# A change to a kernel

A Trainium2 kernel in raw Bass. Each change is traced through the code before it is run; then its result is given, and at the end why.

## The inputs

From the reference program:

~~~python
kernel_name = 'mk_early_fusion_d1_tok_img768_r4_15b259'
~~~

The reference program's inputs, by name, type and shape:

~~~text
x: float32 [32, 224, 224, 3]
txt: float32 [32, 77, 192]
L0_tok_W: float32 [192, 768]
L0_tok_b: float32 [192]
L0_tok_cls_token: float32 [1, 1, 192]
L0_tok_pos_embed: float32 [1, 197, 192]
L0_attn_Wq: float32 [192, 192]
L0_attn_bq: float32 [192]
L0_attn_Wk: float32 [192, 192]
L0_attn_bk: float32 [192]
L0_attn_Wv: float32 [192, 192]
L0_attn_bv: float32 [192]
L0_attn_Wo: float32 [192, 192]
L0_attn_bo: float32 [192]
L0_ffn_Wsc: float32 [192, 4]
L0_ffn_bsc: float32 [4]
L0_ffn_W1c: float32 [4, 192, 768]
L0_ffn_b1c: float32 [4, 768]
L0_ffn_W2c: float32 [4, 768, 192]
L0_ffn_b2c: float32 [4, 192]
L0_ffn_Wsu: float32 [192, 4]
L0_ffn_bsu: float32 [4]
L0_ffn_W1u: float32 [4, 192, 768]
L0_ffn_b1u: float32 [4, 768]
L0_ffn_W2u: float32 [4, 768, 192]
L0_ffn_b2u: float32 [4, 192]
~~~

## The kernel

This version passes the check below. Parts that the changes do not touch are left out, as marked.

~~~python
from contextlib import ExitStack
import numpy as np
import concourse.bass as bass
from concourse import mybir
F32 = mybir.dt.float32
BF16 = mybir.dt.bfloat16
F32R = mybir.dt.float32r
U32 = mybir.dt.uint32
ALU = mybir.AluOpType
ACT = mybir.ActivationFunctionType
AX = mybir.AxisListType
P = 128
# ... lines 13 to 30 left out
N = B * S
# ... lines 32 to 35 left out
ROWS = 256
CT = (N + NX * (ROWS - 1)) // ROWS
UT = (N - CAP + NX * (ROWS - 1)) // ROWS
FIXED = -(-N // ROWS)
DEPTH = 4
TILES = -(-(CT + UT) // DEPTH) * DEPTH
RN = CT * ROWS
# ... lines 43 to 52 left out
KTH = CT
CONSTS = dict(valid=COLS, ids=COLS, away=COLS, seg=NX * COLS, seg9=NX * UNIT, seg96=NX * FLAT, quarter=4, rank=NX, base=2 * NX,
              kth=KTH, tile=TILES, rows=TILES, lane=1, one=2 * NX)
CWIDTH = sum(CONSTS.values())
# ... lines 57 to 66 left out
def item(lag, t):
    if isinstance(lag, str):
        if HURRIED.get(lag) == t:
# ... lines 70 to 73 left out
def ordinals(uses):
    table = {}
    for t in range(TURNS):
        for use, lag in FINAL.get(t, uses) if uses is STEADY else uses:
# ... lines 78 to 88 left out
class Routed:
    def __init__(self, sb):
# ... lines 91 to 95 left out
        self.before = sb("before", [P, P])
# ... lines 97 to 115 left out
        self.srow = sb("srow", [P, CT - FIXED], U32)
# ... lines 117 to 151 left out
def staged_by(n):
    return sum(16 * (GROUP if m % GROUP < GROUP - 1 else GROUP + 3) for m in range(n % 2, n + 1, 2))
# ... lines 154 to 181 left out
def attention(nc, block, sem, H, A, K, rows_d, sorted_d, list_d, out):
    ctx = ExitStack()
    with ctx:
# ... lines 185 to 281 left out
        later = ((w_o, "w_o"), (w_r, "w_r"), (K.before, "before"), (K.consts, "rconsts"))
# ... lines 283 to 390 left out
        def _(pe):
# ... lines 392 to 492 left out
            def rank(u):
# ... lines 494 to 496 left out
                pe.matmul(g[:, 0:n], K.before[:], mine, start=True, stop=True)
# ... lines 498 to 712 left out
        def _(pool):
# ... lines 714 to 744 left out
            def send(t, k):
                n = staging(t)
                if n is not None:
                    send_staged(pool, K, H, sorted_d, n, k)
            for t in map(Turn, range(TURNS)):
# ... lines 750 to 761 left out
                send(t.t, 0)
                if t.at is not None:
                    causal(t.at, 0)
                send(t.t, 1)
# ... lines 766 to 771 left out
                send(t.t, 2)
# ... lines 773 to 1016 left out
                        dve.wait_ge(g_filled[bank("X2t", g - 1)], nth("X2t", g - 1))
                    dve.wait_ge(rstd_ready[LN2T], g + 1)
                    scale(LN2T, 0, xn2t[:], ht[g % 4][:]).then_inc(xn2t_ready, 1)
                if t.mid is not None:
                    b = t.mid
                    dve.wait_ge(r_filled, RND["T", b] + 1)
                    rows = slice(0, JG * SLOT)
                    dve.tensor_reduce(nm[rows, 36:40], R[rows, :, 0:S], AX.X, ALU.max, negate=True).then_inc(r_emptied, 1)
                    x = nm[:, 0:36].rearrange("p (h r) -> p h r", r=3)
                    dve.wait_ge(r_emptied, 4 * b + 3)
                    dve.wait_ge(capped_read, JG * b + JG)
                    dve.tensor_tensor(x[:, :, 2], x[:, :, 1], x[:, :, 2], ALU.min).then_inc(nmax_ready, 1)
                if t.hurried and t.tail[12] == NG - 2:
                    position(t.tail[12])
                if t.tail[10] is not None:
                    g = take("RTt", t.tail[10])
                    emptied("RTt", t.tail[10], dve.tensor_copy(by_token[:, UNIT * t.tail[10] + UNIT - 1, :], g[:, 0:NE]))
                if t.tail[7] is not None:
                    if t.tail[7]:
                        dve.wait_ge(g_filled[bank("ATt", t.tail[7] - 1)], nth("ATt", t.tail[7] - 1))
                    divide("UTt", t.tail[7], 2, attt[:])
                if t.end is not None:
                    g = take("RT", t.end)
                    c = UNIT * (t.end // 4) + 2 * (t.end % 4)
                    emptied("RT", t.end, dve.tensor_copy(by_token[:, c:c + 2, :].rearrange("p c e -> p (c e)"), g[:, 0:2 * NE]))
                if t.tail[10] is not None:
                    dve.wait_ge(g_emptied[bank("RTt", t.tail[10])], nth("RTt", t.tail[10]))
                    if t.hurried:
                        dve.wait_ge(g_emptied[bank("RT", t.end)], nth("RT", t.end))
                    soften(t.tail[10])
                if t.tail[11] is not None:
                    choose(t.tail[11])
                if t.tail[12] is not None and not (t.hurried and t.tail[12] == NG - 2):
                    position(t.tail[12])
                if t.tail[12] == NG - 1:
                    pads()
                if t.t == 4 * (NG - 3) + 13:
                    early_tiles()
                if t.tail[0] is not None:
                    g = t.tail[0]
                    if g:
                        dve.wait_ge(rrt_ready, g)
                    rotate("QKt", g, 2, ropeAt[:], ropeBt[:])
                g = (t.t + 1) // 4
                if t.t % 4 == 3 and g < NG:
                    aggr(LN1T, 1, norm_tail(g))
                    scale_tail(g)
class Tile:
    def __init__(self, quad, i):
        self.quad, self.i, self.n, self.par = quad, i, quad * DEPTH + i, i % 2
        self.number = self.n if isinstance(quad, int) else None
        self.opens = self.number is None or self.number == 0
        self.closes = self.number is None or self.number == STATIC - 1
    def before(self, k):
        return Tile(self.quad, self.i - k) if self.i >= k else Tile(self.quad - 1, self.i - k + DEPTH)
    def next(self):
        return Tile(self.quad + (self.i + 1) // DEPTH, (self.i + 1) % DEPTH)
    def at_least(self, n):
        return self.number is None or self.number >= n
    def sorted(self):
        return self.number is not None and self.number < FIXED
    def both(self):
        return self.number is not None and FIXED <= self.number < CT
    def gathers(self):
        return (self.quad - len(range(self.i, FIXED, DEPTH))) * 32 + 32
    def lists(self):
        return (self.quad - len(range(self.i, FIXED, DEPTH))) * 16 + 16
    def based(self):
        return self.at_least(FIXED)
    def bases(self):
        return (self.quad - len(range(self.i, FIXED, DEPTH))) * 32 + 32
UNITS = GROUP * (NG - 1)
AHEAD = 3
# ... lines 1090 to 1099 stand in the diff
    for n in range(STATIC):
        body(Tile(n // DEPTH, n % DEPTH))
    finish(Tile(STATIC // DEPTH - 1, DEPTH - 1))
    last = load_last(eng)
    with eng.Fori(STATIC // DEPTH, TILES // DEPTH) as quad:
        with eng.If(quad < last + 1):
            for i in range(DEPTH):
                body(Tile(quad, i))
                finish(Tile(quad, i))
        with eng.Else():
            eng.nop()
def experts(nc, block, sem, H, A, K, rows_d, sorted_d, list_d, out):
    ctx = ExitStack()
    with ctx:
        def sb(name, shape, dt=F32):
            return ctx.enter_context(nc.sbuf_tensor(name, shape, dt))
        def ps(name):
            return ctx.enter_context(nc.psum_tensor(name, [P, 512], F32))
        def sems(name, n=DEPTH):
            return [sem(f"{name}{i}") for i in range(n)]
        C, eye, OH, key = K.c, K.ident, K.OH, K.key
        T = sb("T", [P, NX])
        cand = sb("cand", [P, NX])
        step = sb("step", [P, 1])
        gain = sb("gain", [P, NX])
        part = sb("part", [P, NX])
        need = sb("need", [P, NX])
        flag = sb("flag", [P, NX, COLS])
        tie = sb("tie", [P, NX, COLS])
        tie96 = sb("tie96", [P, NX, FLAT])
        run96 = sb("run96", [P, NX, FLAT])
        rk96 = sb("rk96", [P, NX, FLAT])
        mine96 = sb("mine96", [P, NX, NG, 4])
        run_ = sb("run", [P, NX, COLS])
        rk = sb("rk", [P, NX, COLS])
        posf = sb("posf", [P, COLS])
        drop = sb("drop", [P, COLS])
        wrow, lrow, counts, first = K.wrow, K.lrow, K.counts, K.first
        past = sb("late_past", [P, TILES - EARLY, 2 * NX - 1])
        moved = sb("late_moved", [P, TILES - EARLY, 2 * NX - 1])
        tex = sb("late_tex", [P, TILES - EARLY])
        rowf = sb("rowf", [P, TILES - FIXED])
        last_quad = sb("last_quad", [1, 1], U32)
        end_f = sb("end_f", [1, 1])
        quads_f = sb("quads_f", [1, TILES // DEPTH])
        turns_f = sb("turns_f", [1, CT + 1 - FIXED])
        turns = sb("turns", [1, CT + 1 - FIXED], U32)
        warm = sb("warm", [P, 1])
        L = sb("L", [P, TILES * 4])
        gid = [sb(f"gid{i}", [P, 2], U32) for i in range(2 * DEPTH)]
        sid = [sb(f"sid{i}", [P, 2], U32) for i in range(DEPTH)]
        W = [sb(f"W{i}", [P, WCOLS]) for i in range(DEPTH)]
        X = [sb(f"X{i}", [P, 2, RW]) for i in range(DEPTH)]
        late = [sb(f"late_X{i}", [P, 2, RW]) for i in range(DEPTH)]
        base = [sb(f"base_rows{i}", [P, 2, D]) for i in range(DEPTH)]
        XH = [sb(f"XH{i}", [P, 2 * ROWS], F32R) for i in range(2)]
        XL = [sb(f"XL{i}", [P, ROWS], F32R) for i in range(2)]
        Wh = [sb(f"Wh{i}", [P, 2 * FF], F32R) for i in range(2)]
        Wl = [sb(f"Wl{i}", [P, 2 * FF], F32R) for i in range(2)]
        Gl = [sb(f"Gl{i}", [P, FC, ROWS]) for i in range(2)]
        Yb = [sb(f"Yb{i}", [P, 2, D]) for i in range(DEPTH)]
        Y = [sb(f"Y{i}", [P, 2, D]) for i in range(DEPTH)]
        xt_ps, in_col, of_col = (ps(f"{x}_ps") for x in ("xt", "in_col", "of_col"))
        y_ps = [ps(f"y_ps{i}") for i in range(2)]
        h_ps = [ps(f"h_ps{i}") for i in range(3)]
        cnt_ps = in_col[:, 448:448 + NX]
        v = sem("v_steps")
        part_ready, counted = sem("part_ready"), sem("counted")
        ranks_in, ranks_out = sem("ranks_in"), sem("ranks_out")
        placed, ranked = sem("placed"), sem("ranked")
        cleared = sem("cleared")
        sorted_out, spread_out, merged = H.sorted_out, sem("spread_out"), sem("merged")
        list_in = sems("list_in")
        w_in, w2_in = sems("w_in"), sems("w2_in")
        gid_ready, sid_ready = sem("gid_ready"), sem("sid_ready")
        x_in, sorted_in = sems("rows_in"), sems("sorted_in")
        both_in = sems("both_in", CT - FIXED)
        base_in = sems("base_in")
        xt_filled, xh_ready, xt_ready = sem("xt_filled"), sem("xh_ready"), sem("xt_ready")
        wh_ready, wl_ready = sem("wh_ready"), sem("wl_ready")
        h_filled, g_ready = sem("h_filled"), sem("g_ready")
        y_filled, yb_ready, y_ready = sem("y_filled"), sem("yb_ready"), sem("y_ready")
        y_out = sems("y_out")
        apart = {e: sem(f"apart_{i}") for i, e in enumerate((nc.sync.engine, nc.gpsimd.engine))}
        def wait_apart(eng, semaphore, value):
            eng.wait_ge(semaphore, value)
            if not isinstance(value, int):
                eng.sem_inc(apart[eng.engine], 1)
        out_rows = out.rearrange("b s d -> (b s) d")
        all_rows = rows_d.rearrange("b s d -> (b s) d")
        def load_last(eng):
            if eng is not nc.vector:
                eng.wait_ge(placed, 1)
            return eng.value_load(last_quad[0:1, 0:1], min_val=STATIC // DEPTH - 1, max_val=TILES // DEPTH - 1)
        def rows(t):
            return late[t.i] if t.at_least(FIXED) else X[t.i]
        def halves(w, half):
            return w[:, 0:2 * FF].rearrange("p (c h f) -> p c h f", c=2, h=2)[:, :, half, :]
        @block.sync
        def _(sp):
            def load_w(t):
                row = sp.value_load(wrow[0:1, bass.ds(t.n, 1)], min_val=0, max_val=(2 * NX - 1) * P)
                sp.dma_start(W[t.i][:, 0:W2O], A["experts"][bass.ds(row, P), 0:W2O]).then_inc(w_in[t.i], 16)
                if t.sorted():
                    load_sorted(t)
                sp.dma_start(W[t.i][:, W2O:WCOLS], A["experts"][bass.ds(row, P), W2O:WCOLS]).then_inc(w2_in[t.i], 16)
            def load_sorted(t):
                if t.number == 0:
                    for half in range(2):
                        sp.wait_ge(sorted_out[half], 16 * GROUP * len(range(half, GROUP * (NG - 2), 2)))
                if t.number >= DEPTH:
                    sp.wait_ge(sid_ready, t.n - (DEPTH - 1))
                row = sp.value_load(lrow[0:1, bass.ds(t.n, 1)], min_val=0, max_val=NX * RN - ROWS)
                sp.dma_start(X[t.i][:], sorted_d[bass.ds(row, ROWS), :].rearrange("(p k) c -> p k c", k=2)).then_inc(sorted_in[t.i], 16)
            def load_both(n):
                row = sp.value_load(K.srow[0:1, n:n + 1], min_val=0, max_val=NX * RN)
                sp.dma_start(late[(FIXED + n) % DEPTH][:], sorted_d[bass.ds(row, ROWS), :].rearrange("(p k) c -> p k c", k=2)).then_inc(both_in[n], 16)
            def load_list(t):
                if t.at_least(FIXED + DEPTH):
                    wait_apart(sp, list_in[t.i], t.lists() - 16)
                row = sp.value_load(lrow[0:1, bass.ds(t.n, 1)], min_val=0, max_val=NX * RN)
                sp.dma_start(L[:, bass.ds(t.n * 4, 4)], list_d[bass.ds(row, ROWS), :].rearrange("(p k) c -> p (k c)", k=2)).then_inc(list_in[t.i], 16)
            def body(t):
                if t.number == 0:
                    for i in range(DEPTH):
                        load_w(Tile(0, i))
                    for n in (UNITS, UNITS + 1):
                        load_stage(sp, K, H, rows_d, n)
                if t.number == 1:
                    load_stage(sp, K, H, rows_d, UNITS + 2)
                if t.at_least(DEPTH):
                    if t.number == EARLY:
                        sp.wait_ge(placed, 1)
                        for half in range(2):
                            sp.wait_ge(sorted_out[half], 16 * GROUP * len(range(half, GROUP * NG, 2)))
                        sp.wait_ge(H.pads_out, 16 * 2 * NX)
                    if t.number is None:
                        load_list(t)
                    if t.at_least(FIXED + DEPTH):
                        wait_apart(sp, yb_ready, t.n - (DEPTH - 1))
# ... lines 1240 to 1249 stand in the diff
        @block.gpsimd
        def _(pool):
            for n in (UNITS, UNITS + 1):
                prepare(pool, K, H, n)
            for k in range(GROUP):
                send_staged(pool, K, H, sorted_d, UNITS, k)
            pool.sem_inc(gid_ready, FIXED)
            def list_ids(t):
                return L[:, bass.ds(t.n * 4, 4)].rearrange("p (k c) -> p k c", c=2)[:, :, 1]
            def list_scales(t):
                return L[:, bass.ds(t.n * 4, 4)].rearrange("p (k c) -> p k c", c=2)[:, :, 0]
            def gids(t):
                return gid[t.i if t.number is None else t.number % (2 * DEPTH)]
            def target(t):
                return gids(t) if t.at_least(CT) else sid[t.i]
            def cast(t):
                if t.number is None:
                    wait_apart(pool, y_out[t.i], t.quad * 32)
                elif t.number >= FIXED + 2 * DEPTH:
                    pool.wait_ge(x_in[t.i], Tile(t.quad - 2, t.i).gathers())
                wait_apart(pool, list_in[t.i], t.lists())
                pool.tensor_copy(gids(t)[:], list_ids(t)).then_inc(gid_ready, 1)
            def gather(t):
                if t.at_least(FIXED + DEPTH):
                    wait_apart(pool, xt_filled, t.n - (DEPTH - 1))
                if t.both():
                    pool.wait_ge(both_in[t.number - FIXED], 16)
                wait_apart(pool, gid_ready, t.n + 1)
                for k in range(2):
                    pool.indirect_dma_start(late[t.i][:, k, 0:RC], None, all_rows, bass.IndirectOffsetOnAxis(gids(t)[:, k:k + 1], 0),
                                            bounds_check=N - 1, oob_is_err=False).then_inc(x_in[t.i], 16)
            def number(t):
                if t.at_least(DEPTH):
                    wait_apart(pool, y_out[t.i], t.quad * 32)
                if t.sorted():
                    pool.wait_ge(sorted_in[t.i], t.quad * 16 + 16)
                x = rows(t)
                ids = x[:, :, RC + 1] if t.sorted() or t.both() else list_ids(t)
                if t.both():
                    pool.tensor_tensor(x[:, :, RC], x[:, :, RC], list_scales(t), ALU.add).then_inc(merged, 1)
                    pool.tensor_tensor(x[:, :, RC + 1], x[:, :, RC + 1], list_ids(t), ALU.add).then_inc(merged, 1)
                    pool.wait_ge(merged, 3 * (t.number - FIXED) + 2)
                    pool.tensor_scalar(x[:, :, RC + 1], x[:, :, RC + 1], -NOWHERE, None, ALU.add).then_inc(merged, 1)
                    pool.wait_ge(merged, 3 * (t.number - FIXED) + 3)
                pool.tensor_copy(sid[t.i][:], ids).then_inc(sid_ready, 1)
            def fetch(t):
                if t.number is not None and t.number <= CT:
                    if t.number == FIXED:
                        pool.wait_ge(placed, 1)
                        pool.wait_ge(cleared, DEPTH)
                    turned = pool.value_load(turns[0:1, t.number - FIXED:t.number - FIXED + 1], min_val=0, max_val=32)
                    for n in range(t.number - DEPTH, t.number):
                        wait_apart(pool, y_out[n % DEPTH], turned + n // DEPTH * 32)
                if t.at_least(CT):
                    wait_apart(pool, gid_ready, t.n + 1)
                else:
                    number(t)
                    wait_apart(pool, sid_ready, t.n + 1)
                if t.at_least(FIXED + DEPTH):
                    wait_apart(pool, y_ready, t.n - (DEPTH - 1))
                for k in range(2):
                    pool.indirect_dma_start(base[t.i][:, k, :], None, out_rows, bass.IndirectOffsetOnAxis(target(t)[:, k:k + 1], 0),
                                            bounds_check=N - 1, oob_is_err=False).then_inc(base_in[t.i], 16)
            def send(t):
                wait_apart(pool, y_ready, t.n + 1)
                if not t.based():
                    wait_apart(pool, sid_ready, t.n + 1)
                for k in range(2):
                    pool.indirect_dma_start(out_rows, bass.IndirectOffsetOnAxis(target(t)[:, k:k + 1], 0), Y[t.i][:, k, :],
                                            None, bounds_check=N - 1, oob_is_err=False).then_inc(y_out[t.i], 16)
            def body(t):
                if t.number == 1:
                    for k in range(GROUP):
                        send_staged(pool, K, H, sorted_d, UNITS + 1, k)
                if t.number == 2:
                    prepare(pool, K, H, UNITS + 2)
                if t.number == 3:
                    for k in range(GROUP):
                        send_staged(pool, K, H, sorted_d, UNITS + 2, k)
                if t.number is not None and DEPTH <= t.number < DEPTH + NX:
                    if t.number == DEPTH:
                        pool.wait_ge(H.pos_ready, NG + 2)
                    for half in range(2):
                        send_pad(pool, K, sorted_d, half, t.number - DEPTH, H.pads_out)
                if t.number == DEPTH:
                    for x in base:
                        pool.memset(x[:], 0.0).then_inc(cleared, 1)
                if t.number is None:
                    cast(t)
# ... lines 1339 to 1371 stand in the diff
                        send_ids(pool, K, list_d, 1, c, spread_out)
            def finish(t):
                if t.number is not None:
                    send(t.before(1))
                send(t)
                if t.number is None:
                    wait_apart(pool, y_out[t.i], t.quad * 32 + 32)
            tiles(pool, body, load_last, finish)
            for e in y_out:
                pool.wait_ge(e, STATIC // DEPTH * 32)
        @block.tensor
        def _(pe):
            def turn(t):
                if t.sorted():
                    pe.wait_ge(sorted_in[t.i], t.quad * 16 + 16)
                else:
                    pe.wait_ge(x_in[t.i], t.gathers())
                if t.at_least(1):
                    pe.wait_ge(xt_ready, t.n)
                x = rows(t)
                for k in range(2):
                    pe.transpose(xt_ps[:, k * P:(k + 1) * P], x[:, k, 0:P], eye[:])
                    mm = pe.transpose(xt_ps[:, ROWS + k * P:ROWS + (k + 1) * P], x[:, k, D - P:D], eye[:])
                mm.then_inc(xt_filled, 1)
            def up(t):
                for f in range(FC):
                    if f == 0 or f == FC // 2:
                        pe.wait_ge(wl_ready, t.n * 2 + 1 + f // (FC // 2))
                    if f == 0:
                        pe.wait_ge(xt_ready, t.n + 1)
                    if not (t.number == 0 and f < 3):
                        pe.wait_ge(g_ready, t.n * FC + (f - 2))
                    a, b = slice(f * P, (f + 1) * P), slice(FF + f * P, FF + (f + 1) * P)
                    xa, xl, xb = XH[t.par][:, 0:ROWS], XL[t.par][:], XH[t.par][:, ROWS:2 * ROWS]
                    products = ((Wh, a, xa), (Wh, a, xl), (Wl, a, xa), (Wh, b, xb), (Wl, b, xb))
                    for k, (w, cols, x) in enumerate(products):
                        mm = pe.matmul(h_ps[f % 3][:, 0:ROWS], w[t.par][:, cols], x, start=(k == 0), stop=(k == len(products) - 1))
                    mm.then_inc(h_filled, 1)
            def down(t, k):
                if k == 0:
                    pe.wait_ge(g_ready, t.n * FC + FC)
                    pe.wait_ge(w2_in[t.i], t.quad * 16 + 16)
                    if t.at_least(2):
                        pe.wait_ge(yb_ready, t.n - 1)
                for f in range(FC):
                    mm = pe.matmul(y_ps[t.par][:, k * D:(k + 1) * D], Gl[t.par][:, f, k * P:(k + 1) * P],
                                   W[t.i][:, W2O + f * D:W2O + (f + 1) * D], start=(f == 0), stop=(f == FC - 1))
                if k == 1:
                    mm.then_inc(y_filled, 1)
            def ranks(k, src, n):
                pe.wait_ge(ranks_in, k + 1)
                pe.matmul(in_col[:, 0:n], K.before[:], src, start=True, stop=True)
                pe.matmul(of_col[:, 0:n], K.ones[:], src, start=True, stop=True).then_inc(ranks_out, 1)
            def count(n):
                pe.wait_ge(part_ready, n + 1)
                pe.matmul(cnt_ps, K.ones[:], part[:], start=True, stop=True).then_inc(counted, 1)
            def body(t):
                searching = t.number is not None and t.number < SEARCH
                if t.opens:
                    turn(t)
                up(t)
                if searching:
                    count(LEAD + TESTS * t.n)
                if t.number == PLACE:
                    ranks(1, OH[:, 1].rearrange("p e c -> p (e c)"), NX * COLS)
                if not t.closes:
                    turn(t.next())
                if not t.opens:
                    down(t.before(1), 0)
                if searching:
                    count(LEAD + TESTS * t.n + 1)
                if not t.opens:
                    down(t.before(1), 1)
# ... lines 1445 to 1488 left out
        def _(dve):
# ... lines 1490 to 1539 left out
            def add_rest(t):
                if t.at_least(DEPTH):
                    dve.wait_ge(y_out[t.i], t.quad * 32)
                if t.based():
                    dve.wait_ge(base_in[t.i], t.bases())
                dve.wait_ge(yb_ready, t.n + 1)
                x = rows(t)
                for k in range(2):
                    rest = base[t.i][:, k, :] if t.based() else x[:, k, DX:RC]
                    by = x[:, k, RC:RC + 1] if t.sorted() or t.both() else L[:, bass.ds(t.n * 4 + 2 * k, 1)]
                    ins = dve.scalar_tensor_tensor(Y[t.i][:, k, :], Yb[t.i][:, k, :], by, rest, ALU.mult, ALU.add)
                ins.then_inc(y_ready, 1)
            def finish(t):
                if t.number is not None:
                    add_rest(t.before(1))
                add_bias(t)
                add_rest(t)
# ... lines 1557 to 1571 left out
                done(dve.tensor_tensor(tails96(tie96[:]), tail(tie[:]), quarter, ALU.mult))
                dve.sem_inc(ranks_in, 1)
            def drops():
                dve.wait_ge(counted, LEAD + TESTS * SEARCH + 1)
                dve.wait_ge(ranks_out, 1)
                done(dve.tensor_scalar(need[:], cnt_ps, -1.0, float(CAP), ALU.mult, ALU.add))
                n = NX * FLAT
                done(dve.tensor_tensor_scan(flat(run96[:]), C["seg96"], of_col[:, 0:n], 0.0, ALU.mult, ALU.add))
                done(dve.tensor_tensor(flat(rk96[:]), flat(run96[:]), of_col[:, 0:n], ALU.subtract))
                done(dve.tensor_tensor(flat(rk96[:]), flat(rk96[:]), in_col[:, 0:n], ALU.add))
                dve.tensor_copy(full(rk[:]), full96(rk96[:]))
                m = mine96[:].rearrange("p e g q -> p (e g) q")
                done(dve.tensor_tensor(m, tails96(rk96[:]), quarter, ALU.mult))
                done(dve.tensor_reduce(whole(rk[:])[:, :, 8], m, AX.X, ALU.add))
                done(dve.tensor_tensor(rk[:], rk[:], by_e(need[:]), ALU.is_ge))
                done(dve.tensor_tensor(rk[:], rk[:], tie[:], ALU.mult))
                done(dve.tensor_tensor(flag[:], key[:], by_e(T[:]), ALU.is_lt))
                done(dve.tensor_tensor(flag[:], flag[:], OH[:, 0], ALU.mult))
                done(dve.tensor_tensor(flag[:], flag[:], rk[:], ALU.add))
                done(dve.tensor_reduce(drop[:], over_e(flag[:]), AX.X, ALU.add))
                done(dve.tensor_tensor(OH[:, 1], OH[:, 1], by_c(drop[:]), ALU.mult))
                dve.sem_inc(ranks_in, 1)
            def unique_rows():
                dve.wait_ge(ranks_out, 2)
                n = NX * COLS
                done(dve.tensor_tensor_scan(flat(run_[:]), C["seg"], of_col[:, 0:n], 0.0, ALU.mult, ALU.add))
                done(dve.tensor_tensor(flat(rk[:]), flat(run_[:]), of_col[:, 0:n], ALU.subtract))
                done(dve.tensor_tensor(flat(rk[:]), flat(rk[:]), in_col[:, 0:n], ALU.add))
                done(dve.tensor_tensor(rk[:], rk[:], by_e(C["base"][:, NX:2 * NX]), ALU.add))
                done(dve.tensor_tensor(rk[:], rk[:], OH[:, 1], ALU.mult))
                done(dve.tensor_reduce(posf[:], over_e(rk[:]), AX.X, ALU.add))
                done(dve.tensor_scalar(drop[:], drop[:], -AWAY, AWAY, ALU.mult, ALU.add))
                done(dve.tensor_tensor(K.pos[:, 1, :], posf[:], drop[:], ALU.add))
                dve.sem_inc(ranked, 1)
            def unique_tiles():
                done(dve.tensor_tensor(counts[:, 0:NX], K.cnt[:], C["base"][:, 0:NX], ALU.subtract))
                done(dve.tensor_copy(counts[:, NX:2 * NX], run_[:, :, COLS - 1]))
                table(2 * NX, EARLY, TILES)
                done(dve.tensor_tensor(rowf[:], tex[:, FIXED - EARLY:TILES - EARLY], C["rows"][:, FIXED - EARLY:TILES - EARLY], ALU.add))
                done(dve.tensor_scalar(lrow[:, FIXED:TILES], rowf[:], float(ROWS - NX * RN), 0.0, ALU.add, ALU.max))
                done(dve.tensor_scalar(K.srow[:], rowf[:, 0:CT - FIXED], float(NX * RN), None, ALU.min))
                done(dve.tensor_tensor(turns_f[:], C["tile"][0:1, FIXED - EARLY:CT + 1 - EARLY],
                                       first[0:1, NX - 1:NX].broadcast_to([1, CT + 1 - FIXED]), ALU.is_equal))
                done(dve.tensor_scalar(turns[:], turns_f[:], 32.0, None, ALU.mult))
                quads = C["tile"][0:1, 0:TILES:DEPTH]
                done(dve.tensor_scalar(first[0:1, 2 * NX - 1:2 * NX], first[0:1, 2 * NX - 1:2 * NX], float(EARLY), None, ALU.add))
                done(dve.tensor_tensor(quads_f[:], quads, first[0:1, 2 * NX - 1:2 * NX].broadcast_to([1, TILES // DEPTH]), ALU.is_lt))
                done(dve.tensor_reduce(end_f[:], quads_f[:], AX.X, ALU.add))
                done(dve.tensor_scalar(last_quad[:, 0:1], end_f[:], float(STATIC // DEPTH), -1.0, ALU.max, ALU.add))
                dve.sem_inc(placed, 1)
            def body(t):
                searching = t.number is not None and t.number < SEARCH
                if t.opens:
                    split(t, 0)
                    split(t, 1)
                    turned(t)
                if t.number is not None and 0 < t.number <= SEARCH:
                    take(LEAD + TESTS * t.n - 1)
                if searching:
                    test()
                if not t.closes:
                    split(t.next(), 0)
                if searching:
                    take(LEAD + TESTS * t.n)
                    test()
                if not t.closes:
                    turned(t.next())
                if searching:
                    take(LEAD + TESTS * t.n + 1)
                    test()
                if not t.closes:
                    split(t.next(), 1)
                if not t.opens:
# ... lines 1645 to 1655 stand in the diff
                    drops()
                if t.number == PLACE:
                    unique_rows()
                if t.number == PLACE + 1:
                    unique_tiles()
            for k in range(LEAD):
                test()
                take(k)
            tiles(dve, body, load_last, finish)
def build(nc, A, out):
    ctx = ExitStack()
    with ctx:
        K = Routed(lambda name, shape, dt=F32: ctx.enter_context(nc.sbuf_tensor(name, shape, dt)))
        sem = lambda name: ctx.enter_context(nc.semaphore(name))
        H = Handed(sem)
        rows_d = nc.dram_tensor("rows_d", [B, S, RC], F32).ap()
        sorted_d = nc.dram_tensor("sorted_d", [NX * RN + ROWS, RW], F32).ap()
        list_d = nc.dram_tensor("list_d", [ROWS + NX * RN, 2], F32).ap()
        block = ctx.enter_context(nc.Block())
        attention(nc, block, sem, H, A, K, rows_d, sorted_d, list_d, out)
        experts(nc, block, sem, H, A, K, rows_d, sorted_d, list_d, out)
    return nc
IN_NAMES = ["xT", "txt", "ident", "masks", "tmask", "cosw", "sinw", "base", "biasb", "w_emb", "w_qkv", "w_o", "w_r", "rconsts", "before", "experts"]
def layout(I):
    a = {k: np.asarray(v) for k, v in I.items()}
    side, pp = 14, 16
    x = a["x"].reshape(B, side, pp, side, pp, 3).transpose(0, 5, 2, 4, 1, 3).reshape(B, EC, P, NPATCH)
    xT = np.zeros((B, P, EC, NPATCH + 1), np.float32)
    xT[:, :, :, 1:] = x.transpose(0, 2, 1, 3)
    o = {"xT": xT, "txt": a["txt"]}
    o["ident"] = np.eye(P, dtype=np.float32)
    i = np.arange(P)
    o["masks"] = np.where(i[None, :] > i[:, None], BIG, 0.0).astype(np.float32)
    o["tmask"] = np.where(i[None, :TL] > i[:, None] % SLOT, BIG, 0.0).astype(np.float32)
    inv = (1.0 / np.float32(10000.0) ** (np.arange(D // 2, dtype=np.float32) * np.float32(2.0) / np.float32(D))).astype(np.float32)
    ang = (np.concatenate([np.arange(2 * P), 2 * P + np.arange(P) % SLOT]).astype(np.float32)[:, None] * inv[None, :]).astype(np.float32)
    cos = np.repeat(np.cos(ang).astype(np.float32), 2, 1)
    sin = np.repeat(np.sin(ang).astype(np.float32), 2, 1) * np.tile(np.float32([-1, 1]), D // 2)
    tiles = lambda t: np.ascontiguousarray(np.tile(t, (1, 2)).reshape(3, P, 2 * D).transpose(1, 0, 2)).astype(np.float32)
    o["cosw"], o["sinw"] = tiles(cos), tiles(sin)
    pos = np.zeros((2 * P, D), np.float32)
    pos[:NPATCH + 1] = a["L0_tok_pos_embed"][0]
    bias = np.tile(a["L0_tok_b"], (2 * P, 1))
    bias[0] = a["L0_tok_cls_token"][0, 0]
    o["base"] = np.ascontiguousarray(pos.reshape(2, P, D).transpose(1, 0, 2))
    o["biasb"] = np.ascontiguousarray(bias.reshape(2, P, D).transpose(1, 0, 2))
    o["w_emb"] = np.ascontiguousarray(a["L0_tok_W"].T.reshape(EC, P, D).transpose(1, 0, 2))
    def chunks(w, bias):
        c = np.zeros((P, 2, w.shape[1]), np.float32)
        c[:KC, 0], c[:KC, 1], c[KC, 0] = w[:KC], w[KC:], bias
        return c
    o["w_qkv"] = chunks(np.concatenate([a[f"L0_attn_W{k}"] for k in "qkv"], 1), np.concatenate([a[f"L0_attn_b{k}"] for k in "qkv"]))
    o["w_o"] = chunks(a["L0_attn_Wo"], a["L0_attn_bo"])
    o["w_r"] = chunks(np.concatenate([a["L0_ffn_Wsc"], a["L0_ffn_Wsu"]], 1), np.concatenate([a["L0_ffn_bsc"], a["L0_ffn_bsu"]]))
    lane, col = np.arange(P)[:, None], np.arange(COLS)[None, :]
    u, at = col // UNIT, col % UNIT
    tail = at == UNIT - 1
    valid = ~tail | (lane % SLOT < TL)
    ids = np.where(tail, (4 * u + lane // SLOT) * S + 2 * P + lane % SLOT, (4 * u + at // 2) * S + at % 2 * P + lane)
    c = dict(valid=valid, ids=np.where(valid, ids, 0), away=np.where(valid, 0.0, AWAY), seg=np.tile(col > 0, (P, NX)),
             seg9=np.tile(np.arange(UNIT) > 0, (P, NX)), seg96=np.tile(np.arange(FLAT) > 0, (P, NX)),
             quarter=lane // SLOT == np.arange(4)[None, :], rank=np.tile(NX - np.arange(NX), (P, 1)),
             base=np.tile(np.concatenate([RN * np.arange(NX), ROWS + RN * np.arange(NX)]), (P, 1)), kth=np.tile(ROWS * np.arange(KTH), (P, 1)),
             tile=np.tile(np.arange(TILES), (P, 1)), rows=np.tile(ROWS * np.arange(TILES), (P, 1)), lane=lane, one=np.ones((P, 2 * NX)))
    o["rconsts"] = np.concatenate([c[k].astype(np.float32) for k in CONSTS], 1)
    o["before"] = (lane < np.arange(P)[None, :]).astype(np.float32)
    w = np.zeros((2, NX, P, WCOLS), np.float32)
    for i, kind in enumerate("cu"):
        w1 = a[f"L0_ffn_W1{kind}"]
        w[i, :, :, W1O:FF] = w1[:, :P]
        w[i, :, :, FF:B1O] = np.concatenate([w1[:, P:], w1[:, P:]], 1)
        w[i, :, :, W2O:B2O] = a[f"L0_ffn_W2{kind}"].reshape(NX, FC, P, D).transpose(0, 2, 1, 3).reshape(NX, P, FC * D)
# ... lines 1728 to 1743 left out
~~~

## The check

Each version is built for the chip and then run in the instruction-level simulator with its race detector on. The run must end, and the outputs must be finite and agree with the reference within bounds. A version can fail by a data race, a semaphore race, a deadlock, NaN or inf, wrong values, a read of memory that it has not written, or a refusal by the build. The simulator fills memory that was never written with NaN and refuses most reads of bytes that still belong to an earlier tile. The race detector takes semaphore waits and drains, with what follows from them, as order. Queue order serves between TensorE's matmuls and transposes, except in the row-tile case below; on another engine it does not order a compute instruction's write after an earlier compute instruction's read, whatever the distance. It also counts as data races, when nothing orders them, two engines on one PSUM bank and 32-partition quadrant, reads included; two matmuls from different row tiles of one tiling mode into one bank and quadrant; and two Pool instructions in which different Q7 cores both read or both write the same 16 partitions, the cores being counted from each operand's start partition. A wait on an engine's compute instruction covers its earlier compute instructions. Most reads of SBUF or PSUM bytes last written under another tensor's name are refused, padding included.

## Change 1, to the kernel above

~~~diff
--- before.py
+++ after.py
@@ -1090,10 +1090,11 @@
 STATIC = (-(-CT // DEPTH) + 1) * DEPTH
 LEAD, SEARCH, TESTS = 4, 8, 3
 TIES, DROPS, PLACE = SEARCH, SEARCH + 1, SEARCH + 3
-SPREAD = PLACE + 1
-BEFORE = [sum(4 if n < SPREAD + 12 else 3 for n in range(SPREAD, t)) for t in range(FIXED - 2)]
+SPREAD, SPREAD_END = PLACE + 1, FIXED - 1
+BEFORE = [sum(4 if (n - SPREAD) % 4 == 0 else 3 for n in range(SPREAD, t)) for t in range(SPREAD_END + 1)]
 assert (FIXED, CT, STATIC) == (35, 38, 44)
 assert LEAD + SEARCH * TESTS >= 27 and BEFORE[-1] >= COLS
+GATHERED = {SPREAD_END: (FIXED, FIXED + 1), FIXED: (FIXED + 2, FIXED + 3)} | {n: (n + 3,) for n in range(FIXED + 1, STATIC - 3)}
 def static(n):
     return Tile(n // DEPTH, n % DEPTH)
 def tiles(eng, body, load_last, finish):
@@ -1240,10 +1241,12 @@
                     else:
                         sp.wait_ge(y_ready, t.n - (DEPTH - 1))
                     load_w(t)
-                    if t.number == FIXED - AHEAD:
+                    if t.number == SPREAD_END:
                         sp.wait_ge(spread_out, 16 * COLS)
-                    if t.number is not None and FIXED <= t.number + AHEAD < STATIC:
-                        load_list(Tile((t.number + AHEAD) // DEPTH, (t.number + AHEAD) % DEPTH))
+                        for n in range(FIXED, SPREAD_END + AHEAD):
+                            load_list(static(n))
+                    if t.number is not None and SPREAD_END <= t.number < STATIC - AHEAD:
+                        load_list(static(t.number + AHEAD))
                     if EARLY + 2 <= t.n < EARLY + 2 + CT - FIXED if t.number is not None else False:
                         load_both(t.number - EARLY - 2)
             tiles(sp, body, load_last, lambda t: None)
@@ -1339,33 +1342,26 @@
                     gather(t)
                     fetch(t)
                 else:
-                    if 3 <= t.number < FIXED + 3:
+                    if 3 <= t.number < FIXED + 1:
                         send(t.before(3))
-                    if t.number == FIXED + 2:
+                    for n in GATHERED.get(t.number, ()):
+                        cast(static(n))
+                        gather(static(n))
+                    if t.number == FIXED + 1:
+                        send(static(FIXED - 2))
+                        send(static(FIXED - 1))
                         fetch(static(FIXED))
-                    if FIXED - 2 <= t.number <= CT + 2:
-                        gather(static(t.number + 2))
-                    if FIXED - 3 <= t.number <= CT + 2:
-                        cast(static(t.number + 3))
-                    if t.number in (CT, CT + 1):
-                        send(static(t.number - 3))
-                        fetch(static(t.number - 2))
-                    if t.number == CT + 2:
-                        gather(static(CT + 5))
-                        send(static(CT - 1))
-                        for n in range(CT, CT + 4):
-                            fetch(static(n))
-                    if t.number == CT + 4:
-                        send(static(CT))
-                        send(static(CT + 1))
-                        fetch(static(CT + 4))
-                        fetch(static(CT + 5))
-                    if t.number == CT + 5:
-                        send(static(CT + 2))
-                        send(static(CT + 3))
+                    if FIXED + 2 <= t.number <= CT + 1:
+                        send(static(t.number - 2))
+                        fetch(static(t.number - 1))
+                    if CT + 2 <= t.number < STATIC:
+                        fetch(static(t.number - 1))
+                        if t.number == STATIC - 1:
+                            fetch(t)
+                        send(static(t.number - 2))
                 if t.number is not None and 2 <= t.n < FIXED + 2:
                     number(t.before(2))
-                if t.number is not None and SPREAD <= t.number < FIXED - 3:
+                if t.number is not None and SPREAD <= t.number < SPREAD_END:
                     if t.number == SPREAD:
                         pool.wait_ge(ranked, 1)
                     for c in range(min(BEFORE[t.number], COLS), min(BEFORE[t.number + 1], COLS)):
@@ -1645,11 +1641,8 @@
                     add_bias(t.before(1))
                     if not t.before(1).based():
                         add_rest(t.before(1))
-                    if t.number in (FIXED + 1, CT, CT + 2):
-                        add_rest(static({FIXED + 1: FIXED, CT: CT - 2, CT + 2: CT - 1}[t.number]))
-                    if t.number in (CT + 4, CT + 5):
-                        add_rest(static(2 * t.number - CT - 8))
-                        add_rest(static(2 * t.number - CT - 7))
+                    if t.number is not None and t.number >= FIXED + 2:
+                        add_rest(t.before(2))
                 if t.number == TIES:
                     ties()
                 if t.number == DROPS:
~~~

### Trace

1. Hunks in order.
   - Constants: `SPREAD_END` = 34 (FIXED − 1). `BEFORE` becomes a 35-entry table with a 4,3,3,3 rhythm. `GATHERED` is new.
   - SP: the `spread_out` wait moves from tile 32 to 34, and `load_list` is rescheduled. It touches `L`, `list_in` and `lrow`.
   - Pool: the schedule of `send`, `cast`, `gather` and `fetch` changes for tiles 34..43, and the spread range becomes 12..33. It touches `gid`, `sid`, `late`, `base`, `Y`, `sid_ready`, `gid_ready`, `y_out`, `x_in`, `base_in` and `spread_out`.
   - DVE: `add_rest(t.before(2))` from tile 37 on. It touches `Y`, `y_ready` and `base_in`.

2. `BEFORE`. SPREAD = PLACE + 1 = 12. `BEFORE[34]` sums n = 12..33, which is 22 terms, with a 4 at 12, 16, 20, 24, 28 and 32: 66 + 6 = 72. The old last entry, for n = 12..31, was 12·4 + 8·3 = 72, and it met the same assertion `BEFORE[-1] >= COLS`, so the new one meets it too. The largest index used is `BEFORE[t.number + 1]` at tile 33, which is 34 and in range. All columns are sent by the end of Pool body 33. Closed.

3. `GATHERED` is {34: (35, 36), 35: (37, 38)} joined with n: n+3 for n = 36..40, giving 39..43. Each tile 35..43 is cast once, in ascending order. `gid_ready` starts with `pool.sem_inc(gid_ready, FIXED)` = 35, and cast(35) makes it 36, as `wait_apart(pool, gid_ready, t.n + 1)` asks. Closed.

4. SP lists. At 34, SP waits for `spread_out`, then loads 35, 36 (`range(35, 37)`) and 37. Tiles 35..40 load 38..43. Each list is loaded once. Does the wait at 34 form a cycle with Pool body 33?
   - Pool 33 issues send(30), which needs `y_ready` ≥ 31 and `sid_ready` ≥ 31. It then runs number(31), which needs `sorted_in[3]` for tile 31, and then the spread.
   - SP has loaded tile 31, and also tile 34 by `load_w(t)` ahead of the wait.
   - Nothing in Pool 33 needs SP beyond that point.

   For list 39, `lists()` = (9 − 8)·16 + 16 = 32, so SP waits `list_in[3]` ≥ 16, which is list 35. No cycle here.

5. Pool tile 34: send(31), then cast(35), gather(35), cast(36), gather(36), then number(32).
   - cast(35) waits `list_in[3]` ≥ 16, supplied by SP 34 after `y_ready` ≥ 31.
   - gather(35) waits `both_in[0]`, loaded by SP at EARLY + 2. EARLY's value is in left-out lines, but that load's timing is unchanged and `late[3]` has no earlier gather.

   Pool tile 35: send(32), cast and gather of 37 and 38, then number(33). List 38 comes from SP 35 behind `y_ready` ≥ 32. add_rest(31) on DVE needs `y_out[3]` ≥ 7·32 = 224, which is tile 27, sent at Pool 30. Closed.

6. Running count of `sid_ready`. In the printed code only `number` increments it: `pool.tensor_copy(sid[t.i][:], ids).then_inc(sid_ready, 1)`. The call `if t.number is not None and 2 <= t.n < FIXED + 2: number(t.before(2))` stands after the whole if/else block. It runs number(0) at tile 2 and number(33) at tile 35, so after tile 35 the count is 34. number(34) is due at the end of tile 36.

7. Pool tile 36 (FIXED + 1). `3 <= 36 < 36` is false, so the first send is skipped. `GATHERED[36]` = (39,).
   - cast(39) waits `list_in[3]` ≥ 32, from SP 36 behind `y_ready` ≥ 33. DVE supplies that with add_rest(32), which waits `y_out[0]` ≥ 256. That covers tile 28, sent at Pool 31.
   - gather(39) waits `xt_filled` ≥ 36. That is PE's turn(35) in body 34, fed by gather(35). It writes `late[3][:, k, 0:RC]`, while tile 35's ids and scales sit at RC and RC+1, so they survive.

   Pool passes both.

8. The next lines are `send(static(FIXED - 2))`, `send(static(FIXED - 1))` and `fetch(static(FIXED))`. send(33) needs `y_ready` ≥ 34 and `sid_ready` ≥ 34, both reachable. Does send(34) find its ids ready?
   - `y_ready` ≥ 35 needs add_rest(34) on DVE in body 35. It waits `y_out[2]` ≥ 8·32 = 256, which covers tile 30, sent at Pool 33. That is reachable.
   - `based()` is `at_least(35)`, false for 34, so `if not t.based(): wait_apart(pool, sid_ready, t.n + 1)` asks for 35.
   - The count is 34. The 35th increment belongs to number(34), which the Pool stream holds below this send, at the end of the same body.

   The Pool sequencer cannot reach it until the wait passes.

9. Could another increment supply the 35th? fetch(35) calls `number(t)`, since 35 < CT, but it also follows the send. No printed line of another engine increments `sid_ready`; SP only waits on it. The old code did send(34) at tile 37, through `3 <= t.number < FIXED + 3`, one body after number(34). The change moves the send one tile earlier and leaves `number` where it was. Pool therefore waits on its own later instruction.

10. Spread of the stall. base_in for tile 35 is never produced, so DVE add_rest(35) at body 37, `dve.wait_ge(base_in[t.i], t.bases())`, stops too. PE and SP follow through `yb_ready` and `y_ready`. No timeout or alternate path frees Pool.

11. Remaining places, briefly.
   - DVE adds 35..41 through `add_rest(t.before(2))` at tiles 37..43. `finish` adds 42 and 43, so each is added once.
   - Pool sends 35, 36 and 37 at tiles 37..39, then 38..41 at 40..43. `finish` sends 42 and 43.
   - Fetches run 36..38 at 37..39, 39..41 at 40..42, then 42 and 43 at tile 43, each once. The later waits matter only past the stall.
   - The new calls reuse existing operands and helpers, so no new operand form reaches the build, and no buffer grows.

12. Weighing: steps 2 to 7 show no earlier failure in the printed lines. Step 8 is a self-wait in program order on one engine, certain on every schedule: Pool waits for `sid_ready` ≥ 35 with 34 reached and the 35th increment behind the wait. The forecast is a hang in Pool body 36.

Verdict before the run: it deadlocks (chance of passing: 3 in 100).

### Result

The version deadlocked.

~~~text
DeadlockException: Deadlock detected!
simulate(): machine quiescent with 8 timeline(s) still parked — deadlock:
  Core 0: PL waits for an instruction of its own.
  The program has branches, so an instruction said to be still to come may never run.
  Core 0: PL is stuck at I-16684 (RegisterMove, just before kernel.py:1321): sid_ready (Sem197) is 34 and must be >= 35. PL I-16718 (TensorCopy, kernel.py:1297) would add 1, but comes 17 instructions after this wait, on the same engine; 3 more instructions would add to it.
  Core 0: DVE is stuck at I-22437 (EventSemaphore, just before kernel.py:1546): base_in3 (Sem212) is 0 and must be >= 32. PL I-16722 (DMACopy, kernel.py:1314) would add 16, but comes 19 instructions after I-16684, where PL is stuck; 7 more instructions would add to it.
  Core 0: PE is stuck at I-19594 (EventSemaphore, just before kernel.py:1404): wl_ready (Sem217) is 78 and must be >= 79. DVE I-22442 (TensorTensor, kernel.py:1528) would add 1, but comes 4 instructions after I-22437, where DVE is stuck; 17 more instructions would add to it.
  Core 0: ACT is stuck at I-21138 (Activation, kernel.py:1476): h_filled (Sem218) is 234 and must be >= 235. PE I-19599 (Matmult, kernel.py:1404) would add 1, but comes 5 instructions after I-19594, where PE is stuck; 53 more instructions would add to it.
  Core 0: SP is stuck at I-15664 (TensorLoad, kernel.py:1202): yb_ready (Sem221) is 37 and must be >= 38. DVE I-22451 (TensorTensor, kernel.py:1535) would add 1, but c
~~~

## Trying a fix

Step 8 found this fault: Pool (PL) waits at I-16684 for `sid_ready` 35, which is 34, and the needed `TensorCopy` I-16718 comes 17 instructions later. The repair must run number(34) once, before `send(static(FIXED - 1))`. Delaying only that send would leave fetch(35) short of 36.

~~~diff
--- before.py
+++ after.py
@@ -1350,4 +1350,5 @@
                     if t.number == FIXED + 1:
                         send(static(FIXED - 2))
+                        number(static(FIXED - 1))
                         send(static(FIXED - 1))
                         fetch(static(FIXED))
@@ -1360,5 +1361,5 @@
                             fetch(t)
                         send(static(t.number - 2))
-                if t.number is not None and 2 <= t.n < FIXED + 2:
+                if t.number is not None and 2 <= t.n < FIXED + 1:
                     number(t.before(2))
                 if t.number is not None and SPREAD <= t.number < SPREAD_END:
~~~

number(34) needs `y_out[2]` at 256, sent through tile 30, and `sorted_in[2]` at 144, loaded by SP 34. It makes `sid_ready` 35 for send(34), and fetch(35) makes it 36. The shorter range prevents a second number(34). Later fetches precede the additions and sends that need them. A race hidden by the stall in tiles 37 to 43 remains the main risk, but the counts recounted there close, so passing is likely. Chance of passing: 85 in 100.

The patched version passed the check.

The run confirms that number(34) before send(34) ends the hang, and that no race or wrong value hid behind it in bodies 37 to 43; the patched version was not run on a chip. The patch cures the fault and keeps the earlier send and fetch. It gives up only the generic place of number(34). The two hunks ran together, so neither is proven alone, and no other printed send shows the slip.

## Why change 1 failed

One instruction stream cannot pass its own unmet wait, so an increment that it alone supplies has to precede the wait. The rule comes from the code and the message. The kernel before the change kept it by sending tile 34 one body after number(34). A chip would hang too, since the Trainium skill's architecture page gives each engine its own instruction stream and its page on hangs lists unsatisfiable semaphore waits as a cause (not run).

The trace in hindsight. The forecast before the run was right, and step 8 decided it with 34 against 35.
Step 1 is false in "changes for tiles 34..43": the old code also ran cast(35) in body 32, and gather(35) and cast(36) in body 33, and the change takes these away.
Step 8 is false in "The 35th increment belongs to number(34)": the next increment in the stream is number(35), called by fetch(35) ahead of number(34). Step 9 does place that call behind the send, so the finding stands.
Step 10 is false for PE in "PE and SP follow through `yb_ready` and `y_ready`": PE stops at `wl_ready`, short of tile 39's first count. SP does stop at `yb_ready`.
The first result confirms step 7, that Pool passes cast(39) and gather(39), and step 10's stop of DVE. The patched version keeps the schedules of steps 2 to 5 and 11, so those ran through there. Step 5 left the tile of the load at EARLY + 2 to left-out lines.

To carry over. When a change moves a wait earlier on an engine that alone raises its semaphore, or moves the increment later, check that enough of that engine's own increments still precede the wait in program order, counting them up to that exact line.
